# Splitting the high-half copies of the MoE hidden activations between the Scalar and Vector engines

A Trainium2 kernel in raw Bass, reviewed for correctness before it was run.

## The reference

~~~python
import numpy as np
import jax
import jax.numpy as jnp
def _softmax(x, axis=-1):
    return jax.nn.softmax(x, axis=axis)
def _gelu(x):
    return jax.nn.gelu(x, approximate=True)
def _silu(x):
    return jax.nn.silu(x)
def _sigmoid(x):
    return jax.nn.sigmoid(x)
def _layernorm(x, axis=-1, eps=1e-05):
    m = jnp.mean(x, axis=axis, keepdims=True)
    v = jnp.var(x, axis=axis, keepdims=True)
    return (x - m) / jnp.sqrt(v + eps)
def _scatter_add(tgt, idx, src, axis=0):
    return tgt.at[idx].add(src)
def _segment_sum(src, seg, n):
    return jax.ops.segment_sum(src, seg, n)
kernel_name = 'mk_seq_preln_d1_jaxref_r8_a9350a'
def setup_inputs(seed: int=0):
    np.random.seed(seed)
    _w = jnp.asarray
    def _L0_attn_setup():
        import math
        import jax, jax.numpy as jnp
        import numpy as np
        NHEAD = 16
        HEAD_DIM = 64
        D_MODEL = 128
        B, T = (2, 512)
        def _cosformer(x, Wq, bq, Wk, bk, Wv, bv, Wo, bo):
            Bsz, Tlen, _ = x.shape
            H, dh = (NHEAD, HEAD_DIM)
            Q = (x @ Wq + bq).reshape(Bsz, Tlen, H, dh)
            K = (x @ Wk + bk).reshape(Bsz, Tlen, H, dh)
            V = (x @ Wv + bv).reshape(Bsz, Tlen, H, dh)
            Qp = jax.nn.relu(Q)
            Kp = jax.nn.relu(K)
            angles = math.pi / (2.0 * Tlen) * jnp.arange(Tlen, dtype=jnp.float32)
            cosw = jnp.cos(angles)[None, :, None, None]
            sinw = jnp.sin(angles)[None, :, None, None]
            Qc, Qs = (Qp * cosw, Qp * sinw)
            Kc, Ks = (Kp * cosw, Kp * sinw)
            tm = lambda a: jnp.moveaxis(a, 1, 0)
            Qc, Qs, Kc, Ks, Vt = (tm(Qc), tm(Qs), tm(Kc), tm(Ks), tm(V))
            S0 = jnp.zeros((Bsz, H, dh, dh), dtype=x.dtype)
            z0 = jnp.zeros((Bsz, H, dh), dtype=x.dtype)
            def step(carry, inp):
                S_cos, S_sin, z_cos, z_sin = carry
                qc, qs, kc, ks_, v = inp
                S_cos = S_cos + kc[..., :, None] * v[..., None, :]
                S_sin = S_sin + ks_[..., :, None] * v[..., None, :]
                z_cos = z_cos + kc
                z_sin = z_sin + ks_
                num = jnp.einsum('bhi,bhij->bhj', qc, S_cos) + jnp.einsum('bhi,bhij->bhj', qs, S_sin)
                den = jnp.sum(qc * z_cos + qs * z_sin, axis=-1)
                den = jnp.maximum(den, 1e-06)[..., None]
                return ((S_cos, S_sin, z_cos, z_sin), num / den)
            _, out = jax.lax.scan(step, (S0, S0, z0, z0), (Qc, Qs, Kc, Ks, Vt))
            out = jnp.moveaxis(out, 0, 1).reshape(Bsz, Tlen, H * dh)
            return out @ Wo + bo
        key = jax.random.key(seed)
        ks = jax.random.split(key, 9)
        HD = NHEAD * HEAD_DIM
        s_in = 1.0 / math.sqrt(D_MODEL)
        s_out = 1.0 / math.sqrt(HD)
        return {'x': jax.random.normal(ks[0], (B, T, D_MODEL), dtype=jnp.float32), 'Wq': jax.random.normal(ks[1], (D_MODEL, HD), dtype=jnp.float32) * s_in, 'bq': jnp.zeros((HD,), dtype=jnp.float32), 'Wk': jax.random.normal(ks[2], (D_MODEL, HD), dtype=jnp.float32) * s_in, 'bk': jnp.zeros((HD,), dtype=jnp.float32), 'Wv': jax.random.normal(ks[3], (D_MODEL, HD), dtype=jnp.float32) * s_in, 'bv': jnp.zeros((HD,), dtype=jnp.float32), 'Wo': jax.random.normal(ks[4], (HD, D_MODEL), dtype=jnp.float32) * s_out, 'bo': jnp.zeros((D_MODEL,), dtype=jnp.float32)}
    _L0_attn_in = _L0_attn_setup()
    def _L0_ffn_setup():
        import jax, jax.numpy as jnp
        import numpy as np
        B, S, D, E, F, TOP_K = (4, 256, 128, 8, 512, 2)
        key = jax.random.key(seed)
        k0, k1, k2, k3 = jax.random.split(key, 4)
        init = lambda k, shape, fan: (jax.random.normal(k, shape, jnp.float32) / np.sqrt(fan)).astype(jnp.float32)
        return {'x': jax.random.normal(k0, (B, S, D), jnp.float32), 'gate_w': init(k1, (D, E), D), 'w1': init(k2, (E, D, F), D), 'b1': jnp.zeros((E, F), jnp.float32), 'w2': init(k3, (E, F, D), F), 'b2': jnp.zeros((E, D), jnp.float32)}
    _L0_ffn_in = _L0_ffn_setup()
    _d = {'L0_attn_x': _L0_attn_in['x'], 'L0_attn_Wq': _L0_attn_in['Wq'], 'L0_attn_bq': _L0_attn_in['bq'], 'L0_attn_Wk': _L0_attn_in['Wk'], 'L0_attn_bk': _L0_attn_in['bk'], 'L0_attn_Wv': _L0_attn_in['Wv'], 'L0_attn_bv': _L0_attn_in['bv'], 'L0_attn_Wo': _L0_attn_in['Wo'], 'L0_attn_bo': _L0_attn_in['bo'], 'L0_ffn_gate_w': _L0_ffn_in['gate_w'], 'L0_ffn_w1': _L0_ffn_in['w1'], 'L0_ffn_b1': _L0_ffn_in['b1'], 'L0_ffn_w2': _L0_ffn_in['w2'], 'L0_ffn_b2': _L0_ffn_in['b2']}
    _x0 = _d['L0_attn_x']
    _d['L0_attn_x'] = jax.random.normal(jax.random.fold_in(jax.random.key(seed), 1), (1, 2048, 128), dtype=_x0.dtype)
    del _x0
    return _d
def reference(L0_attn_x, L0_attn_Wq, L0_attn_bq, L0_attn_Wk, L0_attn_bk, L0_attn_Wv, L0_attn_bv, L0_attn_Wo, L0_attn_bo, L0_ffn_gate_w, L0_ffn_w1, L0_ffn_b1, L0_ffn_w2, L0_ffn_b2):
    def _L0_attn_ref(x, Wq, bq, Wk, bk, Wv, bv, Wo, bo):
        import math
        import jax, jax.numpy as jnp
        import numpy as np
        NHEAD = 16
        HEAD_DIM = 64
        D_MODEL = 128
        B, T = (2, 512)
        def _cosformer(x, Wq, bq, Wk, bk, Wv, bv, Wo, bo):
            Bsz, Tlen, _ = x.shape
            H, dh = (NHEAD, HEAD_DIM)
            Q = (x @ Wq + bq).reshape(Bsz, Tlen, H, dh)
            K = (x @ Wk + bk).reshape(Bsz, Tlen, H, dh)
            V = (x @ Wv + bv).reshape(Bsz, Tlen, H, dh)
            Qp = jax.nn.relu(Q)
            Kp = jax.nn.relu(K)
            angles = math.pi / (2.0 * Tlen) * jnp.arange(Tlen, dtype=jnp.float32)
            cosw = jnp.cos(angles)[None, :, None, None]
            sinw = jnp.sin(angles)[None, :, None, None]
            Qc, Qs = (Qp * cosw, Qp * sinw)
            Kc, Ks = (Kp * cosw, Kp * sinw)
            tm = lambda a: jnp.moveaxis(a, 1, 0)
            Qc, Qs, Kc, Ks, Vt = (tm(Qc), tm(Qs), tm(Kc), tm(Ks), tm(V))
            S0 = jnp.zeros((Bsz, H, dh, dh), dtype=x.dtype)
            z0 = jnp.zeros((Bsz, H, dh), dtype=x.dtype)
            def step(carry, inp):
                S_cos, S_sin, z_cos, z_sin = carry
                qc, qs, kc, ks_, v = inp
                S_cos = S_cos + kc[..., :, None] * v[..., None, :]
                S_sin = S_sin + ks_[..., :, None] * v[..., None, :]
                z_cos = z_cos + kc
                z_sin = z_sin + ks_
                num = jnp.einsum('bhi,bhij->bhj', qc, S_cos) + jnp.einsum('bhi,bhij->bhj', qs, S_sin)
                den = jnp.sum(qc * z_cos + qs * z_sin, axis=-1)
                den = jnp.maximum(den, 1e-06)[..., None]
                return ((S_cos, S_sin, z_cos, z_sin), num / den)
            _, out = jax.lax.scan(step, (S0, S0, z0, z0), (Qc, Qs, Kc, Ks, Vt))
            out = jnp.moveaxis(out, 0, 1).reshape(Bsz, Tlen, H * dh)
            return out @ Wo + bo
        return _cosformer(x, Wq, bq, Wk, bk, Wv, bv, Wo, bo)
    def _L0_ffn_ref(x, gate_w, w1, b1, w2, b2):
        import jax, jax.numpy as jnp
        import numpy as np
        B, S, D, E, F, TOP_K = (4, 256, 128, 8, 512, 2)
        b, s, d = x.shape
        e = gate_w.shape[1]
        xf = x.reshape(-1, d)
        t = xf.shape[0]
        logits = xf @ gate_w
        top_w, top_idx = jax.lax.top_k(logits, TOP_K)
        top_w = jax.nn.softmax(top_w.astype(jnp.float32), axis=-1).astype(x.dtype)
        combine = jnp.zeros((t, e), x.dtype).at[jnp.arange(t)[:, None], top_idx].add(top_w)
        h = jax.nn.gelu(jnp.einsum('td,edf->tef', xf, w1) + b1, approximate=False)
        y = jnp.einsum('tef,efd->ted', h, w2) + b2
        out = jnp.einsum('ted,te->td', y, combine)
        return out.reshape(b, s, d)
    x = L0_attn_x
    x = x + _L0_attn_ref(_layernorm(x, axis=-1), L0_attn_Wq, L0_attn_bq, L0_attn_Wk, L0_attn_bk, L0_attn_Wv, L0_attn_bv, L0_attn_Wo, L0_attn_bo)
    x = x + _L0_ffn_ref(_layernorm(x, axis=-1), L0_ffn_gate_w, L0_ffn_w1, L0_ffn_b1, L0_ffn_w2, L0_ffn_b2)
    return x
_drawn_inputs = setup_inputs
def setup_inputs(seed=0):
    import zlib
    import numpy as np
    out = dict(_drawn_inputs(seed))
    spreads = {'L0_attn_bq': (0.0, 0.836),
     'L0_attn_bk': (0.0, 1.089),
     'L0_attn_bv': (0.0, 0.1),
     'L0_attn_bo': (0.0, 0.1),
     'L0_ffn_b1': (0.0, 0.1),
     'L0_ffn_b2': (0.0, 0.1)}
    factors = {}
    for name, (base, spread) in spreads.items():
        noise = np.random.default_rng([zlib.crc32(name.encode()), seed]).standard_normal(out[name].shape)
        drawn = base * np.exp(spread * noise) if base else spread * noise
        out[name] = jnp.asarray(drawn.astype(out[name].dtype))
    for name, factor in factors.items():
        out[name] = (out[name] * factor).astype(out[name].dtype)
    return out
~~~

## The kernel before

This version passed the check below.

Parts that the change does not touch are left out, as marked.

~~~python
import math
from contextlib import ExitStack
import numpy as np
import concourse.bass as bass
from concourse import mybir
ALU = mybir.AluOpType
ACT = mybir.ActivationFunctionType
F32 = mybir.dt.float32
F32R = mybir.dt.float32r
U32 = mybir.dt.uint32
P = 128
T, D = 2048, 128
H, DH = 16, 64
HD = H * DH
E, F = 8, 512
EPS = 1e-5
DEN_MIN = 1e-6
NC = T // P
SC = 4
NS = NC // SC
ST = SC * P
NP = H // 2
VW = DH + 1
CS = 2 * VW
GH = 4
NG = H // GH
FB = F // P
EJ = 2
QK_JOBS = 2 * NP
V_JOBS = 2 * SC
K_JOBS = 2 * SC
GROUPS = SC * NG
V_AT = {2 * _m + 2: _m for _m in range(V_JOBS - 1)}
K_AT = {NP + 1 + _m: _m for _m in range(K_JOBS - 1)}
OT_AT, WO_AT, YT_AT, GATE_AT = 2, 4, 11, 14
STATS_AFTER, NORM_AFTER, NORMED_AFTER, YLOW_AFTER, BEST_AFTER = 1, 2, 3, 5, 6
STEPS = EJ * NS
AHEAD = 4
def step(n):
    return n % STEPS // NS, n % NS
def moe_block(nc, x, Wq, bq, Wk, bk, Wv, bv, Wo, bo, gate_w, w1, b1, w2, b2,
              c_rot, c_pair, c_ident, c_iota, out, rows):
    with ExitStack() as ctx:
        def sb(name, shape, dt=F32):
            return ctx.enter_context(nc.sbuf_tensor(name, shape, dt))
        def sem(name):
            return ctx.enter_context(nc.semaphore(name))
        ps = ctx.enter_context(nc.psum_tensor("ps", [P, 8, 512], F32))
# ... lines 49 to 73 left out
        def sb_attn(name, shape):
            return attn.enter_context(nc.sbuf_tensor(name, shape, F32))
# ... lines 76 to 117 left out
        attn.close()
        hT = sb("hT", [P, FB, ST])
        hT_hi = sb("hT_hi", [P, 2, FB, ST], F32R)
        hT_lo = sb("hT_lo", [P, 2, FB, ST], F32R)
        w2_hi = sb("w2_hi", [P, EJ, FB, D], F32R)
        w2_lo = sb("w2_lo", [P, EJ, FB, D], F32R)
        comb_row = sb("comb_row", [P, EJ, T])
        part = sb("part", [P, 2, ST])
        accT = sb("accT", [P, T])
        x_in = [sem(f"x_in{k}") for k in range(NS)]
        pair_in = [sem(f"pair_in{c}") for c in range(SC)]
        c_in = sem("c_in")
        wl_in = [sem(f"wl_in{k}") for k in range(3)]
        brow_in = sem("brow_in")
        memsets = sem("memsets")
        bT_ps = sem("bT_ps")
        bT_ok = sem("bT_ok")
        whi_ok = sem("whi_ok")
        wlo_ok = sem("wlo_ok")
        var1 = sem("var1")
        rstd1_ok = sem("rstd1_ok")
        bn1_ok = sem("bn1_ok")
        mv1_ok = sem("mv1_ok")
        x2_open = sem("x2_open")
        dmax_ok = sem("dmax_ok")
        bn2_ok = sem("bn2_ok")
        mv2_ok = sem("mv2_ok")
        lg_ok = sem("lg_ok")
        top_ok = sem("top_ok")
        idx_ok = sem("idx_ok")
        idxf_ok = sem("idxf_ok")
        wts_ok = sem("wts_ok")
        hot_ok = sem("hot_ok")
        hotw_ok = sem("hotw_ok")
        xh_ok = sem("xh_ok")
        xT_ps = sem("xT_ps")
        xThi_ok = sem("xThi_ok")
        xTlo_ok = sem("xTlo_ok")
        big_ps = sem("big_ps")
        big_ok = sem("big_ok")
        row_in = sem("row_in")
        v_ps = sem("v_ps")
        v_add = sem("v_add")
        kn_ps = sem("kn_ps")
        kn_ok = sem("kn_ok")
        v_rot = sem("v_rot")
        cs_ok = sem("cs_ok")
        vone = sem("vone")
        sc_ps = sem("sc_ps")
        am_ok = sem("am_ok")
        o_ps = sem("o_ps")
        tc_ok = sem("tc_ok")
        tcs_ok = sem("tcs_ok")
        st_ok = sem("st_ok")
        rden_ok = sem("rden_ok")
        on_ok = sem("on_ok")
        oT_ps = sem("oT_ps")
        oT_ok = sem("oT_ok")
        wo_ps = sem("wo_ps")
        x2_ok = sem("x2_ok")
        var2 = sem("var2")
        rstd2_ok = sem("rstd2_ok")
        yh_ok = sem("yh_ok")
        yT_ps = sem("yT_ps")
        yThi_ok = sem("yThi_ok")
        yTlo_ok = sem("yTlo_ok")
        yT_all = sem("yT_all")
        lg_ps = sem("lg_ps")
        gap_ok = sem("gap_ok")
        th_ok = sem("th_ok")
        comb_ok = sem("comb_ok")
        cT_ps = sem("cT_ps")
        cT_ok = sem("cT_ok")
        b2_ps = sem("b2_ps")
        acc0_ok = sem("acc0_ok")
        w1_load = [sem(f"w1_load{j}") for j in range(EJ)]
        w2_load = [sem(f"w2_load{j}") for j in range(EJ)]
        comb_out = sem("comb_out")
        comb_early = sem("comb_early")
        comb_load = [sem(f"comb_load{j}") for j in range(EJ)]
        w2hi_ok = sem("w2hi_ok")
        w2lo_ok = sem("w2lo_ok")
        w1hi_ok = sem("w1hi_ok")
        w1lo_ok = sem("w1lo_ok")
        b1_ok = sem("b1_ok")
        h_ps = sem("h_ps")
        h_ok = sem("h_ok")
        hhi_ok = sem("hhi_ok")
        hlo_ok = sem("hlo_ok")
        y_ps = sem("y_ps")
        part_ok = sem("part_ok")
        accT_zero = sem("accT_zero")
        accT_ok = sem("accT_ok")
        accT_end = sem("accT_end")
        back_ps = sem("back_ps")
        out_ok = sem("out_ok")
        stored = sem("stored")
        block = ctx.enter_context(nc.Block())
        f32 = lambda ap: ap.bitcast(F32)
        @block.sync
        def _(sp):
            xv = x.rearrange("a (c p) d -> p (a c) d", p=P)
            sp.dma_start(x_sb[:, 0:SC, :], xv[:, 0:SC, :]).then_inc(x_in[0], 16)
            sp.dma_start(w_in[1], Wk).then_inc(wl_in[1], 16)
            sp.dma_start(ident[:], c_ident).then_inc(brow_in, 16)
            sp.dma_start(w_in[2], Wv).then_inc(wl_in[2], 16)
            sp.dma_start(rot[:], c_rot.rearrange("p (a c) -> p a c", a=2)).then_inc(row_in, 16)
            sp.dma_start(bv_all[:], bv.rearrange("(a n) -> a n", a=1).broadcast_to([P, HD])).then_inc(row_in, 16)
            sp.dma_start(gate_sb[:], gate_w).then_inc(row_in, 16)
            sp.dma_start(w_in[0], Wq).then_inc(wl_in[0], 16)
            for c in range(SC):
                sp.dma_start(pair[:, c, :], c_pair[:, c, :]).then_inc(pair_in[c], 16)
            sp.dma_start(bo_all[:], bo.rearrange("(a n) -> a n", a=1).broadcast_to([P, D])).then_inc(c_in, 16)
            for k in range(1, NS):
                sp.dma_start(x_sb[:, k * SC:(k + 1) * SC, :], xv[:, k * SC:(k + 1) * SC, :]).then_inc(x_in[k], 16)
            sp.dma_start(b2_sb[:], b2).then_inc(c_in, 16)
            sp.dma_start(iota[:], c_iota).then_inc(c_in, 16)
            sp.dma_start(wo_sb[:], Wo.rearrange("(b p) n -> p b n", p=P)).then_inc(c_in, 16)
            for j in range(EJ):
                sp.dma_start(w1_in[:, j, :], w1[j]).then_inc(w1_load[j], 16)
                sp.dma_start(w2_in[:, j, :, :], w2[j].rearrange("(b p) d -> p b d", p=P)).then_inc(w2_load[j], 16)
            with sp.Fori(1, NS) as i:
                for c in range(SC):
                    sp.wait_ge(am_ok, i * GROUPS - GROUPS + (c + 1) * NG)
                    sp.dma_start(pair[:, c, :], c_pair[:, bass.ds(i * SC + c, 1), :].rearrange("p a t -> p (a t)")
                                 ).then_inc(pair_in[c], 16)
                sp.wait_ge(cT_ok, i)
                sp.dma_start(rows[:, bass.ds(i * ST - ST, ST)], combT[:].rearrange("e c p -> e (c p)")
                             ).then_inc(comb_out, 16)
            sp.wait_ge(cT_ok, NS)
            sp.dma_start(rows[:, (NS - 1) * ST:], combT[:].rearrange("e c p -> e (c p)")).then_inc(comb_out, 16)
            sp.wait_ge(comb_out, 16 * NS)
            for j in range(EJ):
                sp.dma_start(comb_row[:, j, (NS - 1) * ST:], rows[j:j + 1, (NS - 1) * ST:].broadcast_to([P, ST])
                             ).then_inc(comb_load[j], 16)
            with sp.Fori(1, E // EJ) as i:
                for j in range(EJ):
                    sp.wait_ge(w1hi_ok, i * EJ + (j + 1 - EJ))
                    sp.wait_ge(w1lo_ok, i * EJ + (j + 1 - EJ))
                    sp.dma_start(w1_in[:, j, :], w1[bass.ds(i * EJ + j, 1), :, :].rearrange("e d f -> d (e f)")
                                 ).then_inc(w1_load[j], 16)
                    sp.wait_ge(w2hi_ok, i * EJ + (j + 1 - EJ))
                    sp.wait_ge(w2lo_ok, i * EJ + (j + 1 - EJ))
                    sp.dma_start(w2_in[:, j, :, :], w2[bass.ds(i * EJ + j, 1), :, :].rearrange("e (b p) d -> p (e b) d", p=P)
                                 ).then_inc(w2_load[j], 16)
                for j in range(EJ):
                    sp.wait_ge(part_ok, i * STEPS + (j + 1 - EJ) * NS)
                    sp.dma_start(comb_row[:, j, :], rows[bass.ds(i * EJ + j, 1), :].broadcast_to([P, T])
                                 ).then_inc(comb_load[j], 16)
            ov = out.rearrange("a (c p) d -> p (a c) d", p=P)
            for k in range(NS):
                sp.wait_ge(out_ok, k + 1)
                sp.dma_start(ov[:, k * SC:(k + 1) * SC, :], acc[:, k * SC:(k + 1) * SC, :]).then_inc(stored, 16)
            sp.wait_ge(stored, 16 * NS)
        @block.gpsimd
        def _(pool):
            pool.memset(neg_half[:], -0.5).then_inc(memsets, 1)
            pool.memset(state[:], 0.0).then_inc(memsets, 1)
            pool.memset(x_sb[:, NC:, :], 0.0).then_inc(memsets, 1)
            pool.memset(mv[:, NC:, :], 0.0).then_inc(memsets, 1)
            pool.memset(rstd[:, NC:], 0.0).then_inc(memsets, 1)
            pool.wait_ge(memsets, 5)
            for k in range(NS):
                pool.wait_ge(var1, k + 1)
                pool.tensor_tensor(rstd[:, k * SC:(k + 1) * SC], veps[:, k * SC:(k + 1) * SC],
                                   neg_half[:, 0:SC], ALU.pow).then_inc(rstd1_ok, 1)
            def normalise(i, c):
                pool.wait_ge(rden_ok, i * SC + c + 1)
# ... lines 286 to 313 left out
            def add(i, n):
                s = step(n)[1]
                pool.wait_ge(part_ok, i * STEPS + n + 1)
                pool.tensor_tensor(accT[:, s * ST:(s + 1) * ST], accT[:, s * ST:(s + 1) * ST],
                                   part[:, n % 2, :], ALU.add).then_inc(accT_ok, 1)
# ... lines 319 to 321 left out
            with pool.Fori(0, E // EJ - 1) as i:
                for m in range(STEPS):
                    add(i, m + AHEAD - 1)
            for n in range(AHEAD - 1, NS):
                add(E // EJ - 1, n)
        @block.scalar
        def _(act):
# ... lines 329 to 333 left out
            for k in (1, 2, 0):
                act.wait_ge(wl_in[k], 16)
                act.activation(w_hi[k][:], w_in[k], ACT.Copy).then_inc(whi_ok, 1)
                if k == 1:
                    act.wait_ge(bT_ps, 1)
                    act.activation(bcols[:], ps[:, 7, 0:2 * NP + E * FB], ACT.Copy).then_inc(bT_ok, 1)
                    act.wait_ge(xT_ps, 1)
                    act.activation(xT_hi[:], ps[:, 6, :], ACT.Copy).then_inc(xThi_ok, 1)
            act.wait_ge(row_in, 16 * 3)
            act.activation(gate_hi[:], gate_sb[:], ACT.Copy).then_inc(whi_ok, 1)
            act.wait_ge(bT_ok, 1)
            def turn_out(i, c):
                for half in range(2):
                    act.wait_ge(oT_ps, i * 2 * SC + 2 * c + half + 1)
                    act.activation(oT[:, c % 2, half * 4:half * 4 + 4, :],
                                   ps[:, 6 + half, :].rearrange("p (a b) -> p a b", b=P), ACT.Copy
                                   ).then_inc(oT_ok, 1)
            def front(i, tail):
                def keys(m):
                    act.wait_ge(kn_ps, i * K_JOBS + m + 1)
                    act.activation(kn[:, m // 2, (m % 2) * 512:(m % 2) * 512 + 512], ps[:, 5, :], ACT.Copy
                                   ).then_inc(kn_ok, 1)
                for j in range(QK_JOBS):
                    if j in K_AT:
                        keys(K_AT[j])
                    dst = (kT if j < NP else qT)[:, j % NP, :]
                    col = (NP if j < NP else 0) + j % NP
                    act.wait_ge(big_ps, i * QK_JOBS + j + 1)
                    act.activation(dst, ps[:, j % 4, :], ACT.Relu, bias=bcols[:, col:col + 1]).then_inc(big_ok, 1)
                    if tail and j == OT_AT:
                        turn_out(i - 1, SC - 1)
                    if tail and j == YT_AT:
                        act.wait_ge(yT_ps, i)
                        act.activation(yT_hi[:], ps[:, 6, :], ACT.Copy).then_inc(yThi_ok, 1)
                keys(K_JOBS - 1)
            def x_turned(i):
                act.wait_ge(xT_ps, i + 1)
                act.activation(xT_hi[:], ps[:, 6, :], ACT.Copy).then_inc(xThi_ok, 1)
            def comb_turned(i):
                act.wait_ge(cT_ps, i + 1)
                act.activation(combT[:], ps[0:E, 7, :].rearrange("p (a b) -> p a b", b=P), ACT.Copy).then_inc(cT_ok, 1)
            def cos_part(i, n):
                c = n // NG
                act.wait_ge(o_ps, i * GROUPS + n + 1)
                if n >= 2:
                    act.wait_ge(tcs_ok, i * GROUPS + n - 1)
                act.activation(tc[:, n % 2, :, :, :],
                               ps[:, 2 + 2 * (n % 2):4 + 2 * (n % 2), 0:2 * CS]
                               .rearrange("p a (b s v) -> p a b s v", b=2, s=2)[:, :, :, 0, :],
                               ACT.Copy, scale=cs4[:, 0, c:c + 1]).then_inc(tc_ok, 1)
            def attention(i, tail):
                for n in range(GROUPS - 1):
                    c, g = n // NG, n % NG
                    if g == 2 and c >= 1:
                        turn_out(i, c - 1)
                    cos_part(i, n)
                    if tail and n == 1:
                        act.wait_ge(gap_ok, i)
                        act.activation(th[:], gap[:], ACT.Tanh, scale=0.5).then_inc(th_ok, 1)
                    if tail and n == 3:
                        comb_turned(i - 1)
                    if n == GROUPS - 2:
                        x_turned(i + 1)
                if tail:
                    act.wait_ge(comb_out, i * 16)
            front(0, False)
            attention(0, False)
            with act.Fori(1, NS) as i:
                cos_part(i - 1, GROUPS - 1)
                front(i, True)
                attention(i, True)
            def w1_high(i, j):
                act.wait_ge(w1_load[j], i * 16 + 16)
                act.activation(b1_now[:, j * FB:(j + 1) * FB],
                               bcols[:, bass.ds((i * EJ + j) * FB + 2 * NP, FB)], ACT.Copy).then_inc(b1_ok, 1)
                act.activation(w1_hi[:, j, :], w1_in[:, j, :], ACT.Copy).then_inc(w1hi_ok, 1)
            def w2_high(i, j):
                act.wait_ge(w2_load[j], i * 16 + 16)
                act.activation(w2_hi[:, j, :, :], w2_in[:, j, :, :], ACT.Copy).then_inc(w2hi_ok, 1)
            def hidden(i, n, blocks=range(FB)):
                j = step(n)[0]
                if n % NS == 0:
                    act.wait_ge(b1_ok, i * EJ + n // NS + 1)
                for b in blocks:
                    act.wait_ge(h_ps, (i * STEPS + n) * FB + b + 1)
                    if n > 0:
                        act.wait_ge(hlo_ok, (i * STEPS + n - 1) * FB + b + 1)
                    act.activation(hT[:, b, :], ps[:, b, :], ACT.Gelu,
                                   bias=b1_now[:, j * FB + b:j * FB + b + 1]).then_inc(h_ok, 1)
            w1_high(0, 0)
            cos_part(NS - 1, GROUPS - 1)
            act.wait_ge(o_ps, NS * GROUPS)
            w2_high(0, 0)
            hidden(0, 0)
            turn_out(NS - 1, SC - 1)
            w1_high(0, 1)
            hidden(0, 1)
            hidden(0, 2)
            act.wait_ge(yT_ps, NS)
            act.activation(yT_hi[:], ps[:, 6, :], ACT.Copy).then_inc(yThi_ok, 1)
            w2_high(0, 1)
            act.wait_ge(gap_ok, NS)
            act.activation(th[:], gap[:], ACT.Tanh, scale=0.5).then_inc(th_ok, 1)
            hidden(0, 3, blocks=range(0, 2))
            comb_turned(NS - 1)
            hidden(0, 3, blocks=range(2, FB))
            with act.Fori(0, E // EJ - 1) as i:
                for m in range(STEPS):
                    hidden(i, m + AHEAD)
                    if m % NS == 1:
                        w1_high(i + 1, m // NS)
                    if m % NS == 2:
                        act.wait_ge(y_ps, i * STEPS + (m // NS + 1) * NS)
                        w2_high(i + 1, m // NS)
            for n in range(AHEAD, STEPS):
                hidden(E // EJ - 1, n)
        @block.vector
        def _(dve):
            def norm1_stats(k):
                dve.wait_ge(x_in[k], 16)
                for c in range(k * SC, (k + 1) * SC):
                    last = dve.bn_stats(st6[:, c, :], x_sb[:, c, :])
                last.then_inc(bn1_ok, 1)
                dve.wait_ge(bn1_ok, k + 1)
                for c in range(k * SC, (k + 1) * SC):
                    last = dve.bn_aggr(mv[:, c, :], st6[:, c, :])
                last.then_inc(mv1_ok, 1)
                dve.wait_ge(mv1_ok, k + 1)
                dve.tensor_scalar(veps[:, k * SC:(k + 1) * SC], mv[:, k * SC:(k + 1) * SC, 1], EPS, None, ALU.add
                                  ).then_inc(var1, 1)
            def normed(i):
                for c in range(SC):
                    dve.tensor_scalar(xh[:, c, :], x_sb[:, bass.ds(i * SC + c, 1), :].rearrange("p a d -> p (a d)"),
                                      mv[:, bass.ds(i * SC + c, 1), 0], rstd[:, bass.ds(i * SC + c, 1)],
                                      ALU.subtract, ALU.mult).then_inc(xh_ok, 1)
            def low_half(k, count):
                dve.wait_ge(whi_ok, count)
                dve.tensor_tensor(w_lo[k][:], w_in[k], f32(w_hi[k][:]), ALU.subtract).then_inc(wlo_ok, 1)
            def angles(i):
                dve.tensor_copy(cs4[:], rot[:, :, bass.ds(i * SC, SC)]).then_inc(cs_ok, 1)
            def x_low(i):
                dve.wait_ge(xThi_ok, i + 1)
                dve.tensor_tensor(xT_lo[:], ps[:, 6, :], f32(xT_hi[:]), ALU.subtract).then_inc(xTlo_ok, 1)
            def ones_columns(i):
                dve.wait_ge(cs_ok, i + 1)
                for c in range(SC):
                    for s in range(2):
                        last = dve.tensor_copy(vcs[:, c, :, s, DH], cs4[:, s, c:c + 1].broadcast_to([P, H]))
                last.then_inc(vone, 1)
            def values(i, m):
                dve.wait_ge(v_ps, i * V_JOBS + m + 1)
                if m >= 2:
                    dve.wait_ge(v_rot, i * V_JOBS + m - 1)
                dve.tensor_tensor(vb[:, m % 2, :], ps[:, 4, :], bv_all[:, (m % 2) * 512:(m % 2) * 512 + 512],
                                  ALU.add).then_inc(v_add, 1)
                dve.wait_ge(v_add, i * V_JOBS + m + 1)
                for s in range(2):
                    last = dve.tensor_scalar(vcs[:, m // 2, (m % 2) * 8:(m % 2) * 8 + 8, s, 0:DH],
                                             vb[:, m % 2, :].rearrange("p (h d) -> p h d", d=DH),
                                             cs4[:, s, m // 2:m // 2 + 1], None, ALU.mult)
                last.then_inc(v_rot, 1)
            def front(i, tail):
                angles(i)
                ones_columns(i)
                for m in range(V_JOBS):
                    if m == V_JOBS - 1:
                        if not tail:
                            dve.wait_ge(c_in, 16 * 4)
                        masked(i, 0)
                    if not tail and 4 <= m < NS + 3:
# ... lines 504 to 586 left out
                    last = dve.max(top[:, c, :], lg[:, c, :])
                last.then_inc(top_ok, 1)
                dve.wait_ge(top_ok, i + 1)
                dve.tensor_tensor(gap[:], top[:, :, 0], top[:, :, 1], ALU.subtract).then_inc(gap_ok, 1)
                for c in range(SC):
                    last = dve.max_index(idx[:, c, :], top[:, c, :], lg[:, c, :])
                last.then_inc(idx_ok, 1)
                dve.wait_ge(idx_ok, i + 1)
                dve.tensor_copy(idxf[:], idx[:, :, 0:2]).then_inc(idxf_ok, 1)
            def combine(i):
                dve.wait_ge(idxf_ok, i + 1)
                dve.wait_ge(th_ok, i + 1)
                dve.tensor_scalar(wts[:, 0, :], th[:], 0.5, 0.5, ALU.mult, ALU.add)
                dve.tensor_scalar(wts[:, 1, :], th[:], -0.5, 0.5, ALU.mult, ALU.add).then_inc(wts_ok, 1)
                each = [P, 2, SC, E]
                dve.tensor_tensor(hot[:], iota[:, None, None, :].broadcast_to(each),
                                  idxf[:].rearrange("p c k -> p k c")[:, :, :, None].broadcast_to(each),
                                  ALU.is_equal).then_inc(hot_ok, 1)
                dve.wait_ge(wts_ok, i + 1)
                dve.wait_ge(hot_ok, i + 1)
                dve.tensor_tensor(hot[:], hot[:], wts[:, :, :, None].broadcast_to(each), ALU.mult).then_inc(hotw_ok, 1)
                dve.wait_ge(hotw_ok, i + 1)
                dve.tensor_tensor(comb[:], hot[:, 0, :, :], hot[:, 1, :, :], ALU.add).then_inc(comb_ok, 1)
            def open_sum(i):
                dve.wait_ge(b2_ps, i + 1)
                dve.tensor_tensor(acc[:, bass.ds(i * SC, SC), :], ps[:, 6, :].rearrange("p (c d) -> p c d", d=D),
                                  x2[:], ALU.add).then_inc(acc0_ok, 1)
            def open_residual(i):
                dve.tensor_tensor(x2[:], x_sb[:, bass.ds(i * SC, SC), :],
                                  bo_all[:, None, :].broadcast_to([P, SC, D]), ALU.add).then_inc(x2_open, 1)
            def finish(i):
                taken(i, GROUPS - 1)
                residual(i, SC - 2)
            def attention(i, tail):
                for n in range(GROUPS):
                    if tail and n == 6:
                        open_sum(i - 1)
                        dve.wait_ge(acc0_ok, i)
                    if n >= 1:
                        masked(i, n)
                        taken(i, n - 1, opening=not tail and n <= NG)
                    if tail and n == 3:
                        combine(i - 1)
                    if n == 7:
                        open_residual(i)
                    if n == 2 * NG:
                        if not tail:
                            dve.wait_ge(rstd1_ok, NS)
                        normed(i + 1)
                    if n % NG == 1 and n > 2 * NG:
                        if n // NG == 2:
                            dve.wait_ge(x2_open, i + 1)
                        residual(i, n // NG - 2)
                x_low(i + 1)
            norm1_stats(0)
            dve.wait_ge(rstd1_ok, 1)
            normed(0)
            low_half(1, 1)
            x_low(0)
            low_half(2, 2)
            dve.wait_ge(row_in, 16 * 3)
            front(0, False)
            dve.wait_ge(memsets, 5)
            attention(0, False)
            with dve.Fori(1, NS) as i:
                finish(i - 1)
                front(i, True)
                attention(i, True)
            def w1_low(i, j):
                dve.wait_ge(w1hi_ok, i * EJ + j + 1)
                dve.tensor_tensor(w1_lo[:, j, :], w1_in[:, j, :], f32(w1_hi[:, j, :]), ALU.subtract
                                  ).then_inc(w1lo_ok, 1)
            def w2_low(i, j):
                dve.wait_ge(w2hi_ok, i * EJ + j + 1)
                dve.tensor_tensor(w2_lo[:, j, :, :], w2_in[:, j, :, :], f32(w2_hi[:, j, :, :]), ALU.subtract
                                  ).then_inc(w2lo_ok, 1)
            def halves(i, n):
                if n >= 2:
                    dve.wait_ge(y_ps, i * STEPS + n - 1)
                def low(b):
                    dve.wait_ge(hhi_ok, (i * STEPS + n) * FB + b + 1)
                    dve.tensor_tensor(hT_lo[:, n % 2, b, :], hT[:, b, :], f32(hT_hi[:, n % 2, b, :]), ALU.subtract
                                      ).then_inc(hlo_ok, 1)
                for b in range(FB):
                    dve.wait_ge(h_ok, (i * STEPS + n) * FB + b + 1)
                    dve.tensor_copy(hT_hi[:, n % 2, b, :], hT[:, b, :]).then_inc(hhi_ok, 1)
                    if b:
                        low(b - 1)
                low(FB - 1)
            def weigh(i, n, early=False, last=False):
                j, s = step(n)
                dve.wait_ge(y_ps, i * STEPS + n + 1)
                if n >= 2 and not last:
                    dve.wait_ge(accT_ok, i * STEPS + n - 1)
                if last and s >= 2:
                    dve.wait_ge(accT_end, s - 1)
                if not early and s in (0, NS - 1):
                    dve.wait_ge(comb_load[j], (i + n // STEPS) * 16 + 16)
                dve.tensor_tensor(part[:, n % 2, :], ps[:, 4 + n % 2, :], comb_row[:, j, s * ST:(s + 1) * ST],
                                  ALU.mult).then_inc(part_ok, 1)
            def add_last(k):
                dve.wait_ge(accT_ok, E * NS - NS)
                dve.wait_ge(part_ok, E * NS - NS + k + 1)
                dve.tensor_tensor(accT[:, k * ST:(k + 1) * ST], accT[:, k * ST:(k + 1) * ST],
                                  part[:, k % 2, :], ALU.add).then_inc(accT_end, 1)
            def store(k):
                dve.wait_ge(back_ps, k + 1)
                dve.tensor_tensor(acc[:, k * SC:(k + 1) * SC, :], ps[:, 6 + k % 2, :].rearrange("p (c d) -> p c d", d=D),
                                  acc[:, k * SC:(k + 1) * SC, :], ALU.add).then_inc(out_ok, 1)
            w1_low(0, 0)
            finish(NS - 1)
            dve.wait_ge(o_ps, NS * GROUPS)
            w2_low(0, 0)
            halves(0, 0)
            w1_low(0, 1)
            halves(0, 1)
            norm2_stats(NS - 1)
            norm2(NS - 1)
            normed2(NS - 1)
            dve.wait_ge(comb_early, 16 * EJ)
            weigh(0, 0, early=True)
            halves(0, 2)
            y_low(NS - 1)
            w2_low(0, 1)
            weigh(0, 1, early=True)
            best_two(NS - 1)
            combine(NS - 1)
            weigh(0, 2, early=True)
            halves(0, 3)
            open_sum(NS - 1)
            with dve.Fori(0, E // EJ - 1) as i:
                for m in range(STEPS):
                    halves(i, m + AHEAD)
                    weigh(i, m + AHEAD - 1)
                    if m % NS == 1:
                        w1_low(i + 1, m // NS)
                    if m % NS == 2:
                        w2_low(i + 1, m // NS)
            for n in range(AHEAD - 1, STEPS):
                if n + 1 < STEPS:
                    halves(E // EJ - 1, n + 1)
                if n > NS:
                    add_last(n - NS - 1)
                weigh(E // EJ - 1, n, last=n >= NS + 2)
                if n > NS + 1:
                    store(n - NS - 2)
            add_last(NS - 1)
            store(NS - 2)
            store(NS - 1)
        @block.tensor
        def _(pe):
            mm = pe.matmul
            def split3(o, a, b, part_a, part_b):
                mm(o, part_a(a[0]), part_b(b[0]), start=True, stop=False)
                mm(o, part_a(a[0]), part_b(b[1]), start=False, stop=False)
                return mm(o, part_a(a[1]), part_b(b[0]), start=False, stop=True)
            def turn_x(i):
                for c in range(SC):
                    pe.wait_ge(xh_ok, i * SC + c + 1)
                    last = pe.transpose(ps[:, 6, c * P:(c + 1) * P], xh[:, c, :], ident[:])
                last.then_inc(xT_ps, 1)
            def front(i, tail):
                pe.wait_ge(xThi_ok, i + 1)
                pe.wait_ge(xTlo_ok, i + 1)
                def block(j):
                    if j >= 4:
                        pe.wait_ge(big_ok, i * QK_JOBS + j - 3)
                    if not tail and j == NP:
                        pe.wait_ge(whi_ok, 3)
                        pe.wait_ge(wlo_ok, 3)
                    w, b = 1 if j < NP else 0, j % NP
                    split3(ps[:, j % 4, :], (w_hi[w], w_lo[w]), (xT_hi, xT_lo),
                           lambda t: t[:, b * P:(b + 1) * P], lambda t: t[:]).then_inc(big_ps, 1)
# ... lines 760 to 769 left out
                def keys(m):
                    if m == 0:
                        pe.wait_ge(big_ok, i * QK_JOBS + NP)
                    else:
                        pe.wait_ge(kn_ok, i * K_JOBS + m)
                    for q in range(4):
# ... lines 776 to 809 left out
            def outputs(i, n, opening=False):
# ... lines 811 to 827 left out
                for h in range(g * GH, (g + 1) * GH):
                    q, r = h % GH // 2, h % 2
                    for t in (64, 0):
                        mm(ps[t:t + 64, 2 + 2 * (n % 2) + r, q * CS:q * CS + VW],
                           am[:, n % 2, r, q * P + t:q * P + t + 64], vcs[:, c, h, 0, :],
                           start=(q == 0), stop=opening, skip_group_check=True)
                for h in range(g * GH, g * GH if opening else (g + 1) * GH):
                    q, r = h % GH // 2, h % 2
                    rows = slice(64 * r, 64 * r + 64)
# ... lines 837 to 913 left out
            def hidden(i, n, first=False, blocks=range(FB)):
# ... lines 915 to 918 left out
                for b in blocks:
# ... lines 920 to 922 left out
                    if n > 0:
                        pe.wait_ge(h_ok, (i * STEPS + n - 1) * FB + b + 1)
                    split3(ps[:, b, :], (w1_hi, w1_lo), (0, 1),
                           lambda t: t[:, j, b * P:(b + 1) * P], lambda t: yTall[:, t, s * ST:(s + 1) * ST]
                           ).then_inc(h_ps, 1)
            def down(i, n, blocks=range(FB)):
# ... lines 929 to 932 left out
                if n >= 2:
                    pe.wait_ge(part_ok, i * STEPS + n - 1)
                o = ps[:, 4 + n % 2, :]
                for b in blocks:
                    pe.wait_ge(hlo_ok, (i * STEPS + n) * FB + b + 1)
                    mm(o, w2_hi[:, j, b, :], hT_hi[:, n % 2, b, :], start=(b == 0), stop=False)
                    mm(o, w2_hi[:, j, b, :], hT_lo[:, n % 2, b, :], start=False, stop=False)
                    last = mm(o, w2_lo[:, j, b, :], hT_hi[:, n % 2, b, :], start=False, stop=(b == FB - 1))
                if blocks[-1] == FB - 1:
                    last.then_inc(y_ps, 1)
            def turn_back(k):
                if k >= 2:
# ... lines 945 to 970 left out
            with pe.Fori(0, E // EJ - 1) as i:
                for m in range(STEPS):
                    hidden(i, m + AHEAD)
                    down(i, m + AHEAD - 1)
            pe.wait_ge(acc0_ok, NS)
            for n in range(AHEAD - 1, STEPS):
                if n + 1 < STEPS:
                    hidden(E // EJ - 1, n + 1)
                down(E // EJ - 1, n)
# ... lines 980 to 983 left out
_INS = ["L0_attn_x", "L0_attn_Wq", "L0_attn_bq", "L0_attn_Wk", "L0_attn_bk", "L0_attn_Wv", "L0_attn_bv",
        "L0_attn_Wo", "L0_attn_bo", "L0_ffn_gate_w", "L0_ffn_w1", "L0_ffn_b1", "L0_ffn_w2", "L0_ffn_b2"]
def shape_constants():
# ... lines 987 to 993 left out
    iota = np.tile(np.arange(E, dtype=np.float32), (P, 1))
    return {"c_rot": rot, "c_pair": pair, "c_ident": np.eye(P, dtype=np.float32), "c_iota": iota}
def kernel(**inputs):
# ... lines 997 to 1001 left out
    args = [nc.dram_tensor(n, a.shape, mybir.dt.from_np(a.dtype), kind="ExternalInput").ap()
            for n, a in arrays.items()]
    out = nc.dram_tensor("out", (1, T, D), F32, kind="ExternalOutput").ap()
    rows = nc.dram_tensor("rows", (E, T), F32).ap()
# ... lines 1006 to 1009 left out
~~~

## The change

The expert phase splits each gelu output `hT` into a rounded float32r half `hT_hi` and a remainder `hT_lo`, and the Vector engine did both steps for all four blocks. This version gives the high-half copies of the odd blocks to the Scalar engine, which runs each one after a later gelu or directly behind its own. The Vector engine keeps the even copies and all the subtractions. The single semaphore `hhi_ok` becomes `heven_ok` and `hodd_ok`, one for each producer.

~~~diff
--- before.py
+++ after.py
@@ -201,9 +201,10 @@
         w1lo_ok = sem("w1lo_ok")
         b1_ok = sem("b1_ok")
         h_ps = sem("h_ps")
         h_ok = sem("h_ok")
-        hhi_ok = sem("hhi_ok")
+        heven_ok = sem("heven_ok")
+        hodd_ok = sem("hodd_ok")
         hlo_ok = sem("hlo_ok")
         y_ps = sem("y_ps")
         part_ok = sem("part_ok")
         accT_zero = sem("accT_zero")
@@ -419,8 +420,14 @@
                     if n > 0:
                         act.wait_ge(hlo_ok, (i * STEPS + n - 1) * FB + b + 1)
                     act.activation(hT[:, b, :], ps[:, b, :], ACT.Gelu,
                                    bias=b1_now[:, j * FB + b:j * FB + b + 1]).then_inc(h_ok, 1)
+                    if b >= 2:
+                        odd = 1 if b == 2 else 3
+                        if n >= 2 and b == 2:
+                            act.wait_ge(y_ps, i * STEPS + n - 1)
+                        act.wait_ge(h_ok, (i * STEPS + n) * FB + odd + 1)
+                        act.activation(hT_hi[:, n % 2, odd, :], hT[:, odd, :], ACT.Copy).then_inc(hodd_ok, 1)
             w1_high(0, 0)
             cos_part(NS - 1, GROUPS - 1)
             act.wait_ge(o_ps, NS * GROUPS)
             w2_high(0, 0)
@@ -663,17 +670,16 @@
             def halves(i, n):
                 if n >= 2:
                     dve.wait_ge(y_ps, i * STEPS + n - 1)
                 def low(b):
-                    dve.wait_ge(hhi_ok, (i * STEPS + n) * FB + b + 1)
+                    dve.wait_ge(hodd_ok if b % 2 else heven_ok, (i * STEPS + n) * (FB // 2) + b // 2 + 1)
                     dve.tensor_tensor(hT_lo[:, n % 2, b, :], hT[:, b, :], f32(hT_hi[:, n % 2, b, :]), ALU.subtract
                                       ).then_inc(hlo_ok, 1)
-                for b in range(FB):
+                for b in range(0, FB, 2):
                     dve.wait_ge(h_ok, (i * STEPS + n) * FB + b + 1)
-                    dve.tensor_copy(hT_hi[:, n % 2, b, :], hT[:, b, :]).then_inc(hhi_ok, 1)
-                    if b:
-                        low(b - 1)
-                low(FB - 1)
+                    dve.tensor_copy(hT_hi[:, n % 2, b, :], hT[:, b, :]).then_inc(heven_ok, 1)
+                    low(b)
+                    low(b + 1)
             def weigh(i, n, early=False, last=False):
                 j, s = step(n)
                 dve.wait_ge(y_ps, i * STEPS + n + 1)
                 if n >= 2 and not last:
~~~

## The check

The check is the build for the chip, then a run in the instruction-level simulator with its race detector on. The run must end, and the outputs must be finite and agree with the reference within bounds. The ways it can end:

A. it passes
B. a data race: two accesses to the same memory (SBUF, PSUM or DRAM) that nothing orders, a PSUM bank conflict among them
C. a semaphore race: a wait that different increments can meet, or an increment or clear that is not ordered with a wait and can change what the wait sees
D. deadlock or hang: instructions wait on each other for ever, whether the build finds the cycle, the simulator stops, or the run times out
E. NaN or inf turns up in an output or on the way
F. wrong values: finite, but they differ from the reference by more than the check allows
G. a read of memory that was never written or still holds another tile's data, or an access out of bounds
H. the build refuses the kernel: no space, an operand or instruction that the hardware rules do not allow, or a check of the builder such as low-precision accumulation
I. the chip stops the program with an error

## The review, before the run

Constants: NS = 4, STEPS = 8, FB = 4. Let N = i*STEPS + n be the absolute step, 0 to 31.

**Semaphore counts.** Scalar increments `hodd_ok` twice per step, at b = 2 (block 1) and at b = 3 (block 3). Vector increments `heven_ok` twice, for blocks 0 and 2. The wait is `(i * STEPS + n) * (FB // 2) + b // 2 + 1`, which gives 2N+1 for blocks 0 and 1 and 2N+2 for blocks 2 and 3. That matches the production order. A loop trip covers n = 4 to 11 and the next begins at N = 8(i+1)+4, so no step is skipped or repeated. Each new semaphore has one producing engine. `hlo_ok` still rises in the order 0, 1, 2, 3.

**Gelu output to copy on Scalar.** The copy reads `hT[:, odd, :]` after `act.wait_ge(h_ok, ... + odd + 1)`. That is 4N+2 for block 1 and 4N+4 for block 3, so the gelu has completed and is not merely issued. The call split as `range(0, 2)` and `range(2, FB)` still produces block 1's copy, in its second part.

**`hT` reuse.** Gelu b of step N+1 waits for `hlo_ok` at 4N+b+1. Vector's `low(b)` raises that only after waiting for `hodd_ok` or `heven_ok`. Both the copy and the subtraction have therefore finished reading.

**`hT_hi` reuse (two buffers).** The odd writes of step N overwrite what `down` of N-2 read. Scalar waits for `y_ps` at N-1, which is N-1 completed downs, 0 to N-2. The wait sits at b = 2, and block 3 follows in program order. Vector's old `low` reads are covered through `hlo_ok` to the Tensor engine and on to `y_ps`. n%2 carries across trips because STEPS is even.

**Consumer.** For the halves of `hT`, `down` waits only for `hlo_ok`. For odd blocks the chain is copy, `hodd_ok`, `low`, `hlo_ok`, matmul, so the high half has landed.

**Deadlock in the loop.** Block 1's copy waits behind gelu 2. The old Vector loop also passed block 2's `h_ok` wait before `low(1)`, so `hlo_ok` for block 1 depends on no later gelu than before. Gelu 2 of step N needs `hidden(N)`, which the Tensor engine issues after `down(N-2)`. The new `y_ps` wait is therefore already met.

**Deadlock in the prologue.** `hidden(0, 2)` on Scalar now waits for `y_ps` ≥ 1 before the `yT_hi` copy. Vector already requires `y_ps` ≥ 1 in `weigh(0, 0)`, before `y_low`. `down(0, 0)` therefore cannot sit behind work that needs the low half of yT, including `hidden(0, 3)`. `hidden(0, 3)` at b = 2 waits for `y_ps` ≥ 2. `weigh(0, 1)` needs the same count before `combine`, whose result leads to the `cT_ps` that Scalar's `comb_turned` waits for first.

**Memory shared with attention.** This is the place that deserves the least trust. `hT_hi` is allocated after `attn.close()`. Vector used to write it only after `finish(NS - 1)`. Scalar now writes `hT_hi[:, 0, 1]` and `[:, 0, 3]` after `act.wait_ge(o_ps, NS * GROUPS)`, with nothing visible ordering it behind Vector's last `taken`. A race needs a buffer that `taken(GROUPS - 1)` uses, such as `tc` or the running state, to lie about 10–12 or 14–16 KiB into the released area. Buffers last read by the output matmuls are covered by `o_ps`. Scalar already wrote `hT` and `w2_hi` there under the same wait, which suggests that the released set is dead at `o_ps`. Step 1 is safe, because `turn_out(NS - 1, SC - 1)` comes first and depends on that `taken`. The allocation lines are not shown.

**PSUM.** The new copies read SBUF only. Bank use is unchanged.

**Types and numerics.** `ACT.Copy` into float32r is already used for `w2_hi` and `w1_hi`. The remainder subtracts the stored half, so the split stays consistent whichever engine rounds. Shapes are [128, 512] on both sides. The ScalarE activation page of the Trainium skill lists copy as a filler in every table set, so Gelu does not conflict with it.

**Build.** There is one more semaphore and no new SBUF.

Chances: A 86%, B 6%, C 1%, D 3%, E 0.5%, F 1.5%, G 1%, H 0.7%, I 0.3%.

Forecast: A.

## The result

The version passed the check.

## Which parts matter

Each of these was run through the same check:

- the change without its part at lines 423 to 423 (from `w1_high(0, 0)`) of the kernel before: deadlocked ("DeadlockException: Deadlock detected! / simulate(): machine quiescent with 56 timeline(s) still parked — deadlock: /   core 0 I-131: parked on SemWait { wait: SyncWait { sync_type: semaphore, id: 171, ant_name: Some("cT_ok"), wait_mode: sem_ge_imm, wait_value: Some(4), wait_reg: None }, receive_overhead_ns: 0 }")

## Why

**Producer and consumer of the odd halves.** Vector reads `hT_hi` for odd blocks only behind `dve.wait_ge(hodd_ok if b % 2 else heven_ok, (i * STEPS + n) * (FB // 2) + b // 2 + 1)`. With N = i*STEPS + n, that is 2N+1 for block 1 and 2N+2 for block 3. Scalar increments `hodd_ok` once at b = 2 and once at b = 3 in every step, block 1 first, so the counts meet exactly over N = 0 to 31.

The run without the Scalar part decides that these increments are needed. In code order Vector reaches `halves(0, 0)`, copies block 0, runs `low(0)`, then stops at `low(1)` on `hodd_ok` ≥ 1, which nothing raises. `combine(NS - 1)` stands later in Vector's code. The fourth `comb_turned`, which raises `cT_ok` to 4, needs its result. The wait the tool printed, `cT_ok` with value 4, matches `sp.wait_ge(cT_ok, NS)` at the end of that chain. The message names one of 56 parked timelines, so the route from `hodd_ok` to it is read from the code.

**Why two semaphores.** Each has one producing engine. With one shared count, `low(0)` of step 0 would wait for 1, and Scalar's copy of block 1 could supply that 1 before Vector's copy of block 0 had landed. Keeping the old count `(i * STEPS + n) * FB + b + 1` would also fail: `low(2)` of step 0 would want `heven_ok` ≥ 3. Vector's third increment comes in `halves(0, 1)`, which stands later in the same engine's code. Both slips are not run.

**Gelu before copy on one engine.** Block 3's copy directly follows its own gelu. `act.wait_ge(h_ok, (i * STEPS + n) * FB + odd + 1)` asks for 4N+4 there and 4N+2 for block 1, so completion orders them. Without it only issue order would remain; not run.

**Reuse of `hT`.** Gelu b of step N+1 waits for `hlo_ok` ≥ 4N+b+1. For an odd block `low(b)` gives that increment after waiting for `hodd_ok`, so both the copy and the subtraction have read the block.

**Reuse of `hT_hi`.** The odd writes of step N hit the slot `down` read at N-2. `act.wait_ge(y_ps, i * STEPS + n - 1)` at b = 2 asks for downs 0 to N-2. Block 3 follows in program order. In the loop the Tensor engine issues `down` of N-2 before `hidden` of N, so the `h_ps` wait may already imply this. No run drops the wait, so its necessity is unsettled.

**Matmul input.** For the halves of `hT`, the printed part of `down` still waits on `hlo_ok` alone. That suffices because the low half of an odd block is computed only after its high half.

**Prologue.** The `y_ps` ≥ 1 wait in `hidden(0, 2)` stands before Scalar's copy to `yT_hi`. It would have hung if `down(0, 0)` stood behind work needing that copy. The `y_ps` ≥ 2 wait comes after `comb_turned(NS - 1)`. Vector already needs y_ps ≥ 2 in `weigh(0, 1)` before `combine`. The run ended, so neither closes a cycle.

**Memory released by `attn.close()`.** Scalar now writes part of `hT_hi` with no visible order behind Vector's last `taken`. The race detector reported nothing. Whether the addresses do not overlap or a left-out wait orders them is not settled.

**Numbers.** `hT_lo` subtracts the stored `hT_hi`, so the pair stays consistent whichever engine rounds.

## On a chip

The pass does not show that ScalarE on a chip rounds its `ACT.Copy` into float32r as the simulator does, nor that moving the copies saves time; nothing shown settles either. The code limits the first risk, since Vector subtracts the half actually stored and the kernel before already made `w1_hi` and `w2_hi` with the same instruction.

## The review in hindsight

The forecast was right. The deciding step was the count "2N+1 for blocks 0 and 1 and 2N+2 for blocks 2 and 3", set against two increments per step from one engine each. The run without Scalar's copies deadlocked, which agrees with Vector's wait on `hodd_ok` having no other source.

One argument was narrower than its conclusion. For `hidden(0, 2)` the review showed that `down(0, 0)` "cannot sit behind work that needs the low half of yT". Among what the new wait delays is Scalar's copy to `yT_hi`, so work needing only the high half had to be excluded too. The Tensor engine's code up to `down(0, 0)` is among the parts left out, so it is the completed run that closes the point.

The doubt about memory released by the attention phase was placed sensibly. The pass with the race detector on answers it for this run, though not by which mechanism.

## What to carry to other kernels

When one engine's work is split between two and a wait asks for a count that either one's increments could supply, give each producer its own semaphore and recompute every wait for its share of the increments. Then find each wait's source in the other engine's code: with Scalar's part left out, the run deadlocked, and the tool's printed wait, on `cT_ok`, was far from the missing increment. Where the moved work now reads what the same engine has just written, keep a completion wait: the Trainium skill's "VectorE: DVE Perf Modes" reports measured stale reads between consecutive instructions of one engine.
